# A change to a kernel

A Trainium2 kernel in raw Bass. Each change is traced through the code before it is run; then its result is given, and at the end why.

## The inputs

From the reference program:

~~~python
kernel_name = 'mk_seq_postln_d1_jaxref_r8_22b81a'
_drawn_inputs = setup_inputs
def setup_inputs(seed: int=0):
    np.random.seed(seed)
    _w = jnp.asarray
    def _L0_attn_setup():
        import jax, jax.numpy as jnp
        import numpy as np
        DIM = 512
        N_HEADS = 32
        N_KV_HEADS = 8
        HEAD_DIM = DIM // N_HEADS
        N_REP = N_HEADS // N_KV_HEADS
        ROPE_BASE = 500000.0
        B, S = (2, 256)
        def _rope_cos_sin(seq_len, head_dim):
            inv_freq = 1.0 / ROPE_BASE ** (jnp.arange(0, head_dim, 2, dtype=jnp.float32) / head_dim)
            t = jnp.arange(seq_len, dtype=jnp.float32)
            freqs = jnp.outer(t, inv_freq)
            return (jnp.cos(freqs), jnp.sin(freqs))
        def _apply_rope(x, cos, sin):
            half = x.shape[-1] // 2
            x1, x2 = (x[..., :half], x[..., half:])
            return jnp.concatenate([x1 * cos - x2 * sin, x2 * cos + x1 * sin], axis=-1)
        key = jax.random.key(seed)
        k1, k2, k3 = jax.random.split(key, 3)
        x = jax.random.normal(k1, (B, S, DIM), dtype=jnp.float32)
        qkv_out = (N_HEADS + 2 * N_KV_HEADS) * HEAD_DIM
        w_qkv = jax.random.normal(k2, (qkv_out, DIM), dtype=jnp.float32) * DIM ** (-0.5)
        w_o = jax.random.normal(k3, (DIM, DIM), dtype=jnp.float32) * DIM ** (-0.5)
        return {'x': x, 'w_qkv': w_qkv, 'w_o': w_o}
    _L0_attn_in = _L0_attn_setup()
    def _L0_ffn_setup():
        import jax, jax.numpy as jnp
        import numpy as np
        B, S, D, O, E, R = (4, 256, 512, 512, 8, 16)
        SCALING = 32.0 / 16.0
        MAX_THRESHOLD = 0.125
        key = jax.random.key(seed)
        ks = jax.random.split(key, 8)
        return {'x': jax.random.normal(ks[0], (B, S, D), jnp.float32), 'W_base': jax.random.normal(ks[1], (O, D), jnp.float32) * (1.0 / np.sqrt(D)), 'b_base': jax.random.normal(ks[2], (O,), jnp.float32) * 0.02, 'W_gate': jax.random.normal(ks[3], (E, D), jnp.float32) * (1.0 / np.sqrt(D)), 'W_thr': jax.random.normal(ks[4], (D,), jnp.float32) * (1.0 / np.sqrt(D)), 'b_thr': jax.random.normal(ks[5], (1,), jnp.float32) * 0.02, 'A_w': jax.random.normal(ks[6], (E, R, D), jnp.float32) * (1.0 / np.sqrt(D)), 'B_w': jax.random.normal(ks[7], (E, O, R), jnp.float32) * (1.0 / np.sqrt(R))}
    _L0_ffn_in = _L0_ffn_setup()
    _d = {'L0_attn_x': _L0_attn_in['x'], 'L0_attn_w_qkv': _L0_attn_in['w_qkv'], 'L0_attn_w_o': _L0_attn_in['w_o'], 'L0_ffn_W_base': _L0_ffn_in['W_base'], 'L0_ffn_b_base': _L0_ffn_in['b_base'], 'L0_ffn_W_gate': _L0_ffn_in['W_gate'], 'L0_ffn_W_thr': _L0_ffn_in['W_thr'], 'L0_ffn_b_thr': _L0_ffn_in['b_thr'], 'L0_ffn_A_w': _L0_ffn_in['A_w'], 'L0_ffn_B_w': _L0_ffn_in['B_w']}
    _x0 = _d['L0_attn_x']
    _d['L0_attn_x'] = jax.random.normal(jax.random.fold_in(jax.random.key(seed), 1), (4, 256, 512), dtype=_x0.dtype)
    del _x0
    return _d
def setup_inputs(seed=0):
    import zlib
    import numpy as np
    out = dict(_drawn_inputs(seed))
    spreads = {}
    factors = {'L0_ffn_b_base': 5.53}
    for name, (base, spread) in spreads.items():
        noise = np.random.default_rng([zlib.crc32(name.encode()), seed]).standard_normal(out[name].shape)
        drawn = base * np.exp(spread * noise) if base else spread * noise
        out[name] = jnp.asarray(drawn.astype(out[name].dtype))
    for name, factor in factors.items():
        out[name] = (out[name] * factor).astype(out[name].dtype)
    return out
~~~

## The kernel

This version passes the check below. Parts that the changes do not touch are left out, as marked.

~~~python
from contextlib import ExitStack
import math
import concourse.bass as bass
from concourse import mybir
F32 = mybir.dt.float32
F32R = mybir.dt.float32r
BF16 = mybir.dt.bfloat16
F16 = mybir.dt.float16
ALU = mybir.AluOpType
ACT = mybir.ActivationFunctionType
AX = mybir.AxisListType
P = 128
B, S, D = 4, 256, 512
NT = S // P
KC = D // P
G, R, DH = 8, 4, 16
H = G * R
QK = (R + 1) * P
QKV = QK + G * DH
E, LR = 8, 16
AG = E * LR + E + 2
EPS = 1e-5
SCALING = 2.0
MAX_THRESHOLD = 0.125
SCALE = 1.0 / math.sqrt(DH)
Q_PARTS = (0, 1, 0, 1, 2, 0)
K_PARTS = (0, 0, 1, 1, 0, 2)
ROWS = 16 * len(Q_PARTS)
PAIRS = G // 2
QUAD = 2 * DH
UNITS = B * G
PCOLS = R * S + R * P
MASKED = -1e37
WARM_UP = 56
WAIT_WARM = 12
PROBS = 3
GROUP = 2
GROUPS = G // GROUP
V_RING = 3
LAG_ST, LAG_PV = 4, 5
STEPS = UNITS + LAG_PV
PLAN = {
# ... lines 43 to 53 left out
HEAD = (("qkv", 1, 0), ("qkv", 1, 1))
EVACUATED = {0: HEAD[1:]}
SPLIT_STEP = {(1, 0): 0, (1, 1): 1, (1, 2): 2, (2, 0): 6, (2, 1): 7, (2, 2): 7, (3, 0): 14, (3, 1): 15, (3, 2): 18}
FILL_STEP = {1: 3, 2: 11, 3: 20}
CHUNK_STEP = (2, 3, 4, 5, 6, 7, 8, 9, 10, 12)
X_HIGH_STEP, X_LOW_STEP = 3, 6
KINDS = {"q": "qkv", "w": "wo", "y": "yT", "a": "adapt", "f": "ffn", "h": "hT"}
X_TOK_STEP = (11, 17, 25, 33)
def build(nc, xT, x, wqkv, wo, wb, ag, bw, bbase, bthr, tab, out):
    ctx = ExitStack()
    with ctx:
        def sb(name, shape, dt):
            return ctx.enter_context(nc.sbuf_tensor(name, shape, dt))
        def sem(name):
            return ctx.enter_context(nc.semaphore(name))
        raw = sb("raw", [P, 3 * QKV], F32)
        s_buf, y_buf = (raw[:, i * NT * D:(i + 1) * NT * D].rearrange("p (t d) -> p t d", t=NT) for i in range(2))
        h_w = raw[:, 2 * NT * D:2 * NT * D + NT * E * LR].rearrange("p (t n) -> p t n", t=NT)
# ... lines 72 to 101 left out
        mean_var = sb("mean_var", [P, NT, 2], F32)
        var_eps = sb("var_eps", [P, NT], F32)
        rstd = sb("rstd", [P, NT], F32)
# ... lines 105 to 115 left out
        late_hT = [spare_hi[:, 2 * KC * S + i * S:2 * KC * S + (i + 1) * S].rearrange("p (t q) -> p t q", t=NT)
                   for i in range(2)]
        ident = sb("ident", [P, P], F32)
# ... lines 119 to 123 left out
        half = sb("half", [P, NT], F32)
        score = [ctx.enter_context(nc.psum_tensor(f"score{i}", [P, 512], F32)) for i in range(2)]
        st = [ctx.enter_context(nc.psum_tensor(f"st{i}", [P, 512], F32)) for i in range(2)]
        o_ps = ctx.enter_context(nc.psum_tensor("o_ps", [P, 512], F32))
        accs = [ctx.enter_context(nc.psum_tensor(f"acc{i}", [P, 512], F32)) for i in range(2)]
        turn_ps = ctx.enter_context(nc.psum_tensor("turn", [P, 512], F32))
        raw_in = [sem(f"raw_in{i}") for i in range(3)]
        raw_hi = sem("raw_hi")
        raw_lo = sem("raw_lo")
        first_in = [sem(f"first_in{i}") for i in range(4)]
        xT_in, x_in, small_in, tab_in = sem("xT_in"), sem("x_in"), sem("small_in"), sem("tab_in")
        xT_hi_done, xT_lo_done = sem("xT_hi_done"), sem("xT_lo_done")
        consts, ones = sem("consts"), sem("ones")
        acc_full, acc_free, h_copied = sem("acc_full"), sem("acc_free"), sem("h_copied")
        turn_full, turn_free = sem("turn_full"), sem("turn_free")
        swap_done, rope_done, rest_done = sem("swap_done"), sem("rope_done"), sem("rest_done")
        v_step = sem("v_step")
        k_full, rest_first = sem("k_full"), sem("rest_first")
        part_done = [sem(f"part_done{i}") for i in range(3)]
        aug_in = [sem(f"aug_in{i}") for i in range(2)]
        max_in = [sem(f"max_in{i}") for i in range(2)]
        score_full, score_free = sem("score_full"), sem("score_free")
        st_full, exp_done, masked = sem("st_full"), sem("exp_done"), sem("masked")
        pv_done, o_read, attn_done, attn_hi, attn_lo = sem("pv_done"), sem("o_read"), sem("attn_done"), sem("attn_hi"), sem("attn_lo")
        turn_hi = sem("turn_hi")
        stat_done, rstd_done, ln_done, yb_done = sem("stat_done"), sem("rstd_done"), sem("ln_done"), sem("yb_done")
        gate_act, gate_dve, hw_done = sem("gate_act"), sem("gate_dve"), sem("hw_done")
        dve_chain, pool_chain = sem("dve_chain"), sem("pool_chain")
        stored = [sem(f"stored{i}") for i in range(NT)]
        def s_of(b):
            return late_s if b % 2 else s_buf
        def y_of(b):
            return late_y if b % 2 else y_buf
        def yT_of(b):
            return late_yT if b % 2 else (yT_hi, yT_lo)
        def hT_of(b):
            return late_hT if b % 2 else (hT_hi, hT_lo)
        LN, EVAC = ("wo", "ffn"), ("qkv", "wo", "ffn")
        ACC, TURN = ("qkv", "wo", "adapt", "ffn"), ("max", "yT", "hT")
        def pieces(j, late):
            found = []
            for word in PLAN.get(j, "|").split("|")[late].split():
                name, _, q = word.partition(".")
                found.append(((KINDS[name[0]], int(name[1]), int(name[2])), int(q) if q else None))
            return found
        def turns(j, late):
            now = [task for task, q in pieces(j, late) if q is None]
            if not late and j % GROUP == 0 and 0 < j <= UNITS:
                now.insert(0, ("max", (j - 1) // G, (j // GROUP - 1) % GROUPS))
            return now
        def dense_of(j):
            return [task for late in (False, True) for task, q in pieces(j, late) if q == 3]
        def evacuated(j):
            return [*EVACUATED.get(j, ()), *dense_of(j - 1)]
# ... lines 178 to 180 left out
        def nth(task, kinds):
            return sum(t[0] in kinds for t in order[:order.index(task)])
# ... lines 183 to 191 left out
        def bank(task):
            return banks[task]
        def value_bank(b):
            return bank(("qkv", b, 2)) if b else st[1]
        def last_user(task):
            users = [t for t in begun if banks[t] is banks[task]]
            i = users.index(task)
            return users[i - 1] if i else None
# ... lines 200 to 208 left out
        def held(n):
            if n < first_chunks:
                place = (raw[:, 0:2 * S], raw[:, 2 * S:4 * S], raw[:, 4 * S:8 * S], x_tok[:, :, :].rearrange("p t d -> p (t d)"))[n]
                return place.rearrange("p (k n) -> p k n", n=S)
            return raw[:, slot(n) * QKV:slot(n) * QKV + chunks[n][1]]
        def slot(n):
            return (n - first_chunks) % 3
        def landed(n):
            return first_in[n] if n < first_chunks else raw_in[slot(n)]
        def arrived(n):
            return 16 if n < first_chunks else 16 * ((n - first_chunks) // 3 + 1)
        def turned_pair(n):
            if n == 0 or n > 2:
                return swapped[:, :], roped_cos[:, :]
            return prob[:, n - 1, 0:2 * S], prob[:, n - 1, 2 * S:4 * S]
        chunk_step = {n: CHUNK_STEP[n - first_chunks] for n in range(first_chunks, len(chunks))}
        def copies(b):
            return 2 * len(Q_PARTS) * (b // 2 + 1) + (Q_PARTS.count(0) if b % 2 == 0 else 0)
        block = ctx.enter_context(nc.Block())
        @block.sync
        def _(sp):
            def load_chunk(n):
                if n >= first_chunks:
                    sp.wait_ge(raw_lo, max(n - 2, first_chunks))
                sp.dma_start(held(n), chunks[n][0]).then_inc(landed(n), 16)
            def load_xT(b):
                if b:
                    sp.wait_ge(xT_lo_done, b)
                sp.dma_start(xT_raw[:, :, :], xT[b]).then_inc(xT_in, 16)
            def fill_aug(b, kinds):
                i = b % 2
                if b >= 2:
                    sp.wait_ge(st_full, 3 * G * (b - 1))
                for n in kinds:
                    sp.wait_ge(part_done[n], 3 * (b + 1))
                    for s in range(len(Q_PARTS)):
                        if Q_PARTS[s] == n:
# ... lines 246 to 250 left out
            def fill_first(tasks, kinds):
                heads = slice(2 * tasks[0], 2 * tasks[-1] + 2)
                for n in kinds:
                    sp.wait_ge(part_done[n], 3 if n == 2 else tasks[-1] + 1)
                    for s in range(len(Q_PARTS)):
                        if Q_PARTS[s] == n:
                            q = q_aug[0][s:ROWS:len(Q_PARTS), :, :].rearrange("p (g r) t -> p g r t", r=R)
                            sp.dma_start(q[:, :, heads, :], part[n][:, heads, :]).then_inc(aug_in[0], 16)
            def fill_max(b, k):
                n = GROUPS * b + k
                sp.wait_ge(turn_free, nth(("max", b, k), TURN) + 1)
                for c in range(2):
                    sp.dma_start(q_aug[b % 2][ROWS + c:ROWS + c + 1, GROUP * R * k:GROUP * R * (k + 1), :],
                                 m_part[c][:, :]).then_inc(max_in[n % 2], 16)
            load_xT(0)
            for n in range(first_chunks):
                load_chunk(n)
            sp.dma_start(tables[:, :, :], tab).then_inc(tab_in, 16)
            load_xT(1)
            sp.dma_start(b_row[:, :], bbase).then_inc(small_in, 16)
            sp.dma_start(b_thr[:, :], bthr).then_inc(small_in, 16)
            fill_first((0,), (0,))
            load_xT(2)
            fill_first((1,), (0,))
            fill_first((0, 1), (1,))
            fill_first((0, 1), (2,))
            sp.dma_start(k_aug[0][K_PARTS.index(2):ROWS:len(K_PARTS), :, :], part[2][:, R, :]).then_inc(aug_in[0], 16)
            def store(b, t):
                sp.wait_ge(ln_done, nth(("ffn", b, t), LN) + 1)
                sp.dma_start(out[b][:, t, :], s_of(b)[:, t, :]).then_inc(stored[t], 16)
            for j in range(STEPS):
                for n in chunk_step:
                    if chunk_step[n] == j + 1:
                        load_chunk(n)
                if j == 0:
                    load_xT(3)
                for b in range(B):
                    if j == X_TOK_STEP[b]:
                        if b:
                            sp.wait_ge(acc_free, nth(("wo", b - 1, 1), EVAC) + 1)
                        sp.dma_start(x_tok[:, :, :], x[b]).then_inc(x_in, 16)
                for kind, b, t in turns(j, False):
                    if kind == "max":
                        fill_max(b, t)
                for b in range(1, B):
                    if j == FILL_STEP[b]:
                        fill_aug(b, (0,))
                    if j == FILL_STEP[b] + 1:
                        fill_aug(b, (1, 2))
                for kind, b, t in dense_of(j - 2):
                    if kind == "ffn":
                        store(b, t)
            for kind, b, t in dense_of(STEPS - 1) + dense_of(STEPS):
                if kind == "ffn":
                    store(b, t)
            for t in range(NT):
                sp.wait_ge(stored[t], 16 * B)
        @block.tensor
        def _(pe):
            def take(task, kinds, full, free):
                n = nth(task, kinds)
                if n:
                    pe.wait_ge(free, n)
            def three(dst, a_hi, a_lo, b_hi, b_lo, first, last):
                pe.matmul(dst, a_hi, b_hi, start=first, stop=False)
                pe.matmul(dst, a_hi, b_lo, start=False, stop=False)
                return pe.matmul(dst, a_lo, b_hi, start=False, stop=last)
            def bank_free(task):
                owner = last_user(task)
                if owner is None:
                    if task in tail:
                        pe.wait_ge(score_free, 3 * UNITS)
                elif owner[0] == "adapt":
                    pe.wait_ge(h_copied, owner[1] + 1)
                else:
                    pe.wait_ge(acc_free, nth(owner, EVAC) + 1)
            def dense_quarter(task, q):
                kind, b, t = task
# ... lines 329 to 355 left out
                elif kind == "adapt":
                    tt = q // 2
                    pe.wait_ge(turn_free, nth(("yT", b, tt), TURN) + 1)
                    for k in (2 * (q % 2), 2 * (q % 2) + 1):
                        if b == 0 and q == 0:
# ... lines 361 to 363 left out
                else:
# ... lines 365 to 372 left out
                    else:
                        if q == 0:
                            pe.wait_ge(turn_free, nth(("yT", b, t), TURN) + 1)
                        last = three(acc[:, :], yT_of(b)[0][:, t, q, :], yT_of(b)[1][:, t, q, :], wb_hi[:, q, :], wb_lo[:, q, :],
                                     q == 0, False)
                    if kind == "ffn" and q == KC - 1 and b < B - 1:
                        pe.wait_ge(turn_free, nth(("hT", b, t), TURN) + 1)
                        last = three(acc[:, :], hT_of(b)[0][:, t, :], hT_of(b)[1][:, t, :], bw_hi[:, :], bw_lo[:, :], False, True)
                if q == 3 and not (kind == "ffn" and b == B - 1):
                    last.then_inc(acc_full, 1)
            def adapters(t):
                pe.wait_ge(turn_free, nth(("hT", B - 1, t), TURN) + 1)
                three(bank(("ffn", B - 1, t))[:, :], late_hT[0][:, t, :], late_hT[1][:, t, :], bw_hi[:, :], bw_lo[:, :],
                      False, True).then_inc(acc_full, 1)
# ... lines 387 to 440 left out
                        last = pe.matmul(o_ps[QUAD * r:QUAD * (r + 1), odd * S + kb * P:(odd + 1) * S],
                                         v_one[:, b % V_RING, kb, g, :], (late if kb else early)[:, r, :],
                                         start=(not odd and kb == 0), stop=True, skip_group_check=True)
                last.then_inc(pv_done, 1)
            def max_turn(b, k):
                take(("max", b, k), TURN, turn_full, turn_free)
                pe.wait_ge(score_free, 3 * GROUP * (GROUPS * b + k + 1))
                pe.transpose(turn_ps[0:NT * GROUP * R, 0:P], neg_max[:, (GROUPS * b + k) % 2, :, :].rearrange("p h t -> p (h t)"),
                             ident[:, :]).then_inc(turn_full, 1)
            def turn_rows(task, src, ready, count):
                take(task, TURN, turn_full, turn_free)
                pe.wait_ge(ready, count)
                for k in range(KC):
                    last = pe.transpose(turn_ps[:, k * P:(k + 1) * P], src[:, k * P:(k + 1) * P], ident[:, :])
                last.then_inc(turn_full, 1)
            def turn(task):
                kind, b, t = task
                if kind == "max":
                    max_turn(b, t)
                if kind == "yT":
                    turn_rows(task, y_of(b)[:, t, :], ln_done, nth(("wo", b, t), LN) + 1)
                if kind == "hT":
                    take(task, TURN, turn_full, turn_free)
                    pe.wait_ge(hw_done, b + 1)
                    pe.transpose(turn_ps[:, 0:P], h_w[:, t, :], ident[:, :]).then_inc(turn_full, 1)
            def dense(j, late):
                for task, q in pieces(j, late):
                    if q is None:
                        turn(task)
                    else:
                        dense_quarter(task, q)
            pe.wait_ge(consts, 2)
            for _ in range(WARM_UP):
                pe.matmul(score[0][:, 0:P], ident_b[:, :], ident_b[:, :], start=True, stop=True)
            for i in range(3):
                for q in range(4):
                    dense_quarter(("qkv", 0, i), q)
            for task in HEAD:
                for q in range(4):
                    dense_quarter(task, q)
            for q in range(2):
                dense_quarter(("qkv", 1, 2), q)
            for _ in range(WAIT_WARM):
                pe.matmul(score[1][:, 0:P], ident_b[:, :], ident_b[:, :], start=True, stop=True)
            for j in range(STEPS):
                first, second, third = j < UNITS, 0 <= j - LAG_ST < UNITS, 0 <= j - LAG_PV < UNITS
                if second:
# ... lines 488 to 507 left out
        def _(act):
            def high(n):
                act.wait_ge(landed(n), arrived(n))
                _, _, hi, _, scale = chunks[n]
                act.activation(hi, held(n), ACT.Copy, scale=scale).then_inc(raw_hi, 1)
            def x_high(b):
                act.wait_ge(xT_in, 16 * (b + 1))
                if b == 2:
                    act.wait_ge(acc_full, nth(("qkv", 0, 2), ACC) + 1)
                act.activation(x_home[b][0], xT_raw[:, :, :], ACT.Copy).then_inc(xT_hi_done, 1)
            def value_copy(b):
                acc = value_bank(b)
                act.wait_ge(acc_full, nth(("qkv", b, 2), ACC) + 1)
                if b >= V_RING:
                    act.wait_ge(pv_done, G * (b - V_RING + 1))
                if b == 0:
                    act.wait_ge(consts, 5)
                act.activation(v_one[:, b % V_RING, :, :, 0:DH].rearrange("p t g d -> p (t g) d"),
                               acc[:, S:2 * S].rearrange("p (n d) -> p n d", d=DH), ACT.Copy).then_inc(v_step, 1)
            def qkv(b, i):
                acc = bank(("qkv", b, i))
# ... lines 529 to 536 left out
                swapped = turned_pair(n)[0]
                act.activation(swapped[0:64, 0:w], acc[64:128, 0:w], ACT.Copy).then_inc(swap_done, 1)
                act.activation(swapped[64:128, 0:w], acc[0:64, 0:w], ACT.Copy).then_inc(swap_done, 1)
                if i == 2 and b:
                    value_copy(b)
            def exps(u, n):
                i = u % PROBS
                if u >= PROBS and n == 0:
                    act.wait_ge(pv_done, u - PROBS + 1)
                use = 3 * u + n
                act.wait_ge(st_full, use + 1)
                act.activation(prob[:, i, n * 512:(n + 1) * 512], st[use % 2][:, :], ACT.Exp, scale=SCALE).then_inc(exp_done, 1)
            def attn_high(n):
                b, pair = divmod(n, PAIRS)
                act.wait_ge(attn_done, n + 1)
                if n == PAIRS:
                    act.wait_ge(acc_full, nth(("qkv", 1, 2), ACC) + 1)
                if b >= 2 and pair == 0:
                    act.wait_ge(acc_full, nth(("wo", b - 2, NT - 1), ACC) + 1)
                act.activation(aT_hi[:, b % 2, pair, :], attn[:, n % 2, :], ACT.Copy).then_inc(attn_hi, 1)
            def turned(task):
                kind, b, t = task
                act.wait_ge(turn_full, nth(task, TURN) + 1)
                if b == 0:
                    act.wait_ge(acc_full, nth(("qkv", 3, 2), ACC) + 1)
                if b >= 2:
                    act.wait_ge(acc_full, nth(("ffn", b - 2, t), ACC) + 1)
                act.activation(yT_of(b)[0][:, t, :, :].rearrange("p k q -> p (k q)"), turn_ps[:, :], ACT.Copy).then_inc(turn_hi, 1)
            def h_turned(task):
                kind, b, t = task
                act.wait_ge(turn_full, nth(task, TURN) + 1)
                if b >= 2:
                    act.wait_ge(acc_full, nth(("ffn", b - 2, t), ACC) + 1)
                act.activation(hT_of(b)[0][:, t, :], turn_ps[:, 0:P], ACT.Copy).then_inc(turn_hi, 1)
            def adapt(task):
                kind, b, t = task
                act.wait_ge(acc_full, nth(task, ACC) + 1)
                if b:
                    act.wait_ge(hw_done, b)
                act.activation(h_raw[:, :, :], bank(task)[:, :].rearrange("p (t n) -> p t n", t=NT)[:, :, 0:AG],
                               ACT.Copy).then_inc(h_copied, 1)
            def normalize(n, src, dst, t):
                act.wait_ge(rstd_done, n + 1)
                act.activation(dst, src, ACT.Identity, bias=shift[:, t:t + 1],
                               scale=rstd[:, t:t + 1]).then_inc(ln_done, 1)
            def turn(task):
                if task[0] == "yT":
                    turned(task)
                if task[0] == "hT":
                    h_turned(task)
            def gate(b):
                act.wait_ge(gate_dve, b + 1)
                if b == 0:
                    act.wait_ge(consts, 4)
                for t in range(NT):
                    act.activation(gate_e[:, t, :], h_raw[:, t, E * LR:E * LR + E], ACT.Exp, bias=neg_top[:, t:t + 1],
                                   accum_out=gate_c[:, 0, t:t + 1]).then_inc(gate_act, 1)
                act.activation(gate_c[:, 1, :], h_raw[:, :, AG - 2], ACT.Exp, scale=-1.0,
                               bias=b_thr[:, 0:1]).then_inc(gate_act, 1)
            def tiles_of(i):
                return slice(2 * i, min(2 * i + 2, R + 1))
            def split_first(b, i):
                act.wait_ge(rope_done, 3 * b + i + 1)
                if b:
                    act.wait_ge(aug_in[(b - 1) % 2], 16 * copies(b - 1))
                act.activation(part[0][:, tiles_of(i), :], qk[:, tiles_of(i), :], ACT.Copy).then_inc(part_done[0], 1)
            def split_second(b, i):
                if b == 0 and i == 0:
                    act.wait_ge(rest_first, 1)
                else:
                    act.wait_ge(rest_done, 3 * b + i)
                act.activation(part[1][:, tiles_of(i), :], qk[:, tiles_of(i), :], ACT.Copy).then_inc(part_done[1], 1)
            x_high(0)
            for n in range(first_chunks):
# ... lines 611 to 614 left out
            split_first(0, 0)
            qkv(0, 2)
            split_first(0, 1)
            split_second(0, 0)
            split_first(0, 2)
            split_second(0, 1)
            split_second(0, 2)
            for n in (0, 1):
                act.wait_ge(part_done[n], 3)
                for s in range(len(K_PARTS)):
                    if K_PARTS[s] == n:
                        act.dma_start(k_aug[0][s:ROWS:len(K_PARTS), :, :], part[n][:, R, :]).then_inc(aug_in[0], 16)
            qkv(1, 0)
            value_copy(0)
            x_high(2)
            def layer_norm(task):
                kind, b, t = task
                if kind == "wo":
                    normalize(nth(task, LN), s_of(b)[:, t, :], y_of(b)[:, t, :], t)
                if kind == "ffn":
                    normalize(nth(task, LN), y_of(b)[:, t, :], s_of(b)[:, t, :], t)
            for j in range(STEPS):
                second = 0 <= j - LAG_ST < UNITS
                if second:
                    exps(j - LAG_ST, 0)
                    exps(j - LAG_ST, 1)
                for task in dense_of(j - 2):
                    layer_norm(task)
                if second:
                    exps(j - LAG_ST, 2)
                for task in turns(j, False):
                    turn(task)
                for kind, b, t in evacuated(j):
                    if kind == "qkv":
                        qkv(b, t)
                    if kind == "adapt":
                        adapt((kind, b, t))
                if j < STEPS - 1 and 0 <= j - LAG_PV - 1 and (j - LAG_PV - 1) % 2:
                    attn_high((j - LAG_PV - 1) // 2)
                for b in range(1, B):
                    for i in range(3):
                        if SPLIT_STEP[b, i] == j - 1:
                            split_second(b, i)
                for b in range(1, B):
                    for i in range(3):
                        if SPLIT_STEP[b, i] == j:
                            split_first(b, i)
                for kind, b, t in dense_of(j - 1):
                    if kind == "adapt":
                        gate(b)
                if j == STEPS - 1:
                    attn_high((j - LAG_PV) // 2)
                for n in chunk_step:
                    if chunk_step[n] == j:
                        high(n)
                if j == X_HIGH_STEP:
                    x_high(3)
            b = B - 1
            turn(("hT", b - 1, 0))
            layer_norm(("wo", b, 0))
            turn(("yT", b, 0))
            turn(("hT", b - 1, 1))
            layer_norm(("wo", b, 1))
            turn(("yT", b, 1))
            layer_norm(("ffn", b - 1, 0))
            adapt(("adapt", b, 0))
            gate(b)
            turn(("hT", b, 0))
            turn(("hT", b, 1))
            layer_norm(("ffn", b - 1, 1))
            layer_norm(("ffn", b, 0))
            layer_norm(("ffn", b, 1))
        @block.vector
        def _(dve):
            links = [0]
            def link(ins):
                links[0] += 1
                ins.then_inc(dve_chain, 1)
                dve.wait_ge(dve_chain, links[0])
            def low(n):
                dve.wait_ge(raw_hi, n + 1)
                _, _, hi, lo, scale = chunks[n]
                dve.scalar_tensor_tensor(lo, held(n), scale, hi.bitcast(F32), ALU.mult,
                                         ALU.subtract).then_inc(raw_lo, 1)
            def x_low(b):
                dve.wait_ge(xT_hi_done, b + 1)
                dve.tensor_tensor(x_home[b][1], xT_raw[:, :, :], x_home[b][0].bitcast(F32),
                                  ALU.subtract).then_inc(xT_lo_done, 1)
            def qkv(b, i):
                n = 3 * b + i
                acc = bank(("qkv", b, i))
                if n == 2:
                    dve.wait_ge(k_full, 1)
# ... lines 708 to 722 left out
            def maximum(u, i):
                b, g = divmod(u, G)
                n = u // GROUP
                if u % GROUP == 0 and i == 0 and n >= 2:
                    dve.wait_ge(turn_full, nth(("max", (n - 2) // GROUPS, (n - 2) % GROUPS), TURN) + 1)
                t, first, heads = ((0, 0, 4), (1, 0, 2), (1, 2, 2))[i]
                use = 3 * u + i
# ... lines 730 to 734 left out
            def max_parts(b, k):
                n = GROUPS * b + k
                dve.wait_ge(turn_full, nth(("max", b, k), TURN) + 1)
                if n:
                    dve.wait_ge(max_in[(n - 1) % 2], 32 * ((n - 1) // 2 + 1))
                src = turn_ps[0:NT * GROUP * R, 0:P]
                link(dve.tensor_copy(m_part[0][:, :], src))
                dve.tensor_tensor(m_part[1][:, :], src, m_part[0][:, :], ALU.subtract).then_inc(turn_free, 1)
            def normalize(n):
                dve.wait_ge(pv_done, 2 * n + 2)
                dve.transpose(o_turn[:, :, :, :].rearrange("p o k c -> p (o k c)"), o_ps[:, :]).then_inc(o_read, 1)
                dve.wait_ge(o_read, n + 1)
                link(dve.reciprocal(o_inv[:, :, :], o_turn[:, :, :, DH]))
                o_norm = o_turn[:, 0, :, :]
                link(dve.tensor_tensor(o_norm.rearrange("p k (o d) -> p k o d", o=2), o_turn[:, :, :, 0:DH].rearrange("p o k d -> p k o d"),
                                       o_inv[:, :, :].rearrange("p o k -> p k o").unsqueeze(3).broadcast_to(
                                           [P, S // QUAD, 2, DH]), ALU.mult))
                if n >= 2:
                    dve.wait_ge(attn_lo, n - 1)
                dve.transpose(attn[:, n % 2, :], o_norm.rearrange("p k c -> p (k c)")).then_inc(attn_done, 1)
            def turned(task):
                kind, b, t = task
                dve.wait_ge(turn_hi, nth(task, ("yT", "hT")) + 1)
                if kind == "hT":
                    hi, lo, src = hT_of(b)[0][:, t, :], hT_of(b)[1][:, t, :], turn_ps[:, 0:P]
                else:
                    hi, lo = (x_[:, t, :, :].rearrange("p k q -> p (k q)") for x_ in yT_of(b))
                    src = turn_ps[:, :]
                dve.tensor_tensor(lo, src, hi.bitcast(F32), ALU.subtract).then_inc(turn_free, 1)
            def residual(task):
                kind, b, t = task
                dve.wait_ge(acc_full, nth(task, ACC) + 1)
                if nth(task, LN) >= 2:
                    dve.wait_ge(ln_done, nth(task, LN) - 1)
                if kind == "wo":
                    dve.wait_ge(x_in, 16 * (b + 1))
                    if b >= 2:
                        dve.wait_ge(stored[t], 16 * (b - 1))
                    res, dst = x_tok[:, t, :], s_of(b)[:, t, :]
                else:
                    dve.wait_ge(yb_done, NT * b + t + 1)
                    res, dst = s_of(b)[:, t, :], y_of(b)[:, t, :]
                dve.tensor_tensor(dst, bank(task)[:, :], res, ALU.add).then_inc(acc_free, 1)
            def moments(task):
                kind, b, t = task
                dve.wait_ge(acc_free, nth(task, EVAC) + 1)
                link(dve.bn_stats(stats[:, t, :], (s_of(b) if kind == "wo" else y_of(b))[:, t, :]))
                dve.bn_aggr(mean_var[:, t, :], stats[:, t, :]).then_inc(stat_done, 1)
            def chained(ins):
                links[0] += 1
                ins.then_inc(dve_chain, 1)
            def after_chained():
                dve.wait_ge(dve_chain, links[0])
            wide = [P, NT, E]
            def gate_top(b):
                dve.wait_ge(h_copied, b + 1)
                dve.tensor_reduce(neg_top[:, :], h_raw[:, :, E * LR:E * LR + E], AX.X, ALU.max,
                                  negate=True).then_inc(gate_dve, 1)
            def gate_one(b):
                dve.wait_ge(gate_act, 3 * (b + 1))
                chained(dve.tensor_scalar(gate_c[:, 1, :], gate_c[:, 1, :], 1.0, None, ALU.add))
            def gate_inverse(b):
                after_chained()
                link(dve.reciprocal(gate_r[:, :, :], gate_c[:, :, :]))
                dve.tensor_scalar(gate_t[:, :], gate_r[:, 1, :], MAX_THRESHOLD, None, ALU.mult)
                chained(dve.tensor_tensor(gate_w[:, :, :], gate_e[:, :, :],
                                          gate_r[:, 0, :].unsqueeze(2).broadcast_to(wide), ALU.mult))
            def gate_threshold(b):
                after_chained()
                link(dve.tensor_tensor(gate_w[:, :, :], gate_w[:, :, :],
                                       gate_t[:, :].unsqueeze(2).broadcast_to(wide), ALU.subtract))
                chained(dve.tensor_scalar(gate_w[:, :, :], gate_w[:, :, :], 0.0, None, ALU.max))
            def gate_sum(b):
                after_chained()
                link(dve.tensor_reduce(w_sum[:, :], gate_w[:, :, :], AX.X, ALU.add))
                chained(dve.scalar_tensor_tensor(w_sum[:, :], w_sum[:, :], 0.0, w_sum[:, :], ALU.is_equal, ALU.add))
            def gate_weights(b):
                after_chained()
                link(dve.reciprocal(w_inv[:, :], w_sum[:, :]))
                link(dve.tensor_tensor(gate_w[:, :, :], gate_w[:, :, :],
                                       w_inv[:, :].unsqueeze(2).broadcast_to(wide), ALU.mult))
                if b:
                    dve.wait_ge(turn_full, nth(("hT", b - 1, NT - 1), TURN) + 1)
                for t in range(NT):
                    ins = dve.tensor_tensor(h_w[:, t, :].rearrange("p (e r) -> p e r", e=E),
                                            h_raw[:, t, 0:E * LR].rearrange("p (e r) -> p e r", e=E),
                                            gate_w[:, t, :].unsqueeze(2).broadcast_to([P, E, LR]), ALU.mult)
                ins.then_inc(hw_done, 1)
            def turn(task):
                if task[0] == "max":
                    max_parts(task[1], task[2])
                else:
                    turned(task)
            def rotate(i):
                tiles = 2 if i < 2 else 1
                sin = tables[:, 1:2, :].broadcast_to([P, tiles, S])
                swapped = turned_pair(i)[0]
                swap = swapped[:, 0:tiles * S].rearrange("p (i t) -> p i t", i=tiles)
                chained(dve.tensor_tensor(swap, swap, sin, ALU.mult))
            def rotate_add(i):
                tiles = 2 if i < 2 else 1
                swapped, roped_cos = turned_pair(i)
                after_chained()
                dve.tensor_tensor(qk[:, 2 * i:2 * i + tiles, :].rearrange("p i t -> p (i t)"), roped_cos[:, 0:tiles * S],
                                  swapped[:, 0:tiles * S], ALU.add).then_inc(rope_done, 1)
            def split_first(i):
                c = slice(2 * i, min(2 * i + 2, R + 1))
                dve.wait_ge(part_done[0], i + 1)
                dve.tensor_tensor(qk[:, c, :], qk[:, c, :], part[0][:, c, :], ALU.subtract).then_inc(rest_done, 1)
            def split_second(i):
                c = slice(2 * i, min(2 * i + 2, R + 1))
                dve.wait_ge(part_done[1], i + 1)
                dve.wait_ge(rest_done, i)
                dve.tensor_tensor(part[2][:, c, :], qk[:, c, :], part[1][:, c, :], ALU.subtract).then_inc(part_done[2], 1)
            for i in range(2):
                dve.memset(k_aug[i][ROWS:ROWS + 2, :, :], 1.0).then_inc(ones, 1)
            x_low(0)
            for n in range(first_chunks):
                low(n)
            qkv(0, 0)
            rotate(0)
            rotate_add(0)
            qkv(0, 1)
            rotate(1)
            rotate_add(1)
            qkv(0, 2)
            rotate(2)
            rotate_add(2)
            split_first(1)
            split_first(2)
            split_second(1)
            split_second(2)
            qkv(1, 0)
            def statistics(task):
                residual(task)
                moments(task)
            for j in range(STEPS):
                first = j < UNITS
                gates = [b for kind, b, t in dense_of(j - 1) if kind == "adapt"]
                if first:
                    maximum(j, 0)
                    maximum(j, 1)
                for task in turns(j, False):
                    if task[0] == "max":
                        turn(task)
                if j >= UNITS and (j - LAG_PV) % 2 and j < STEPS - 1:
                    normalize((j - LAG_PV) // 2)
                for b in gates:
                    gate_top(b)
                for task in dense_of(j - 1):
                    if task[0] in LN:
                        statistics(task)
                for task in turns(j, False):
                    if task[0] == "hT":
                        turn(task)
                if first:
                    maximum(j, 2)
                for task in turns(j, False):
# ... lines 893 to 907 left out
                    normalize((j - LAG_PV) // 2)
                for kind, b, t in dense_of(j - 2):
                    if kind == "adapt":
                        gate_sum(b)
                        gate_weights(b)
            b = B - 1
            gate_sum(b - 1)
            gate_weights(b - 1)
            statistics(("wo", b, 0))
            turn(("hT", b - 1, 0))
            statistics(("wo", b, 1))
            turn(("yT", b, 0))
            turn(("hT", b - 1, 1))
            turn(("yT", b, 1))
            statistics(("ffn", b - 1, 0))
            gate_top(b)
            gate_one(b)
            gate_inverse(b)
            gate_threshold(b)
            gate_sum(b)
            gate_weights(b)
            residual(("ffn", b - 1, 1))
            turn(("hT", b, 0))
            turn(("hT", b, 1))
            moments(("ffn", b - 1, 1))
            statistics(("ffn", b, 0))
            statistics(("ffn", b, 1))
        @block.gpsimd
        def _(pool):
            links = [0]
            def link(ins):
                links[0] += 1
                ins.then_inc(pool_chain, 1)
                pool.wait_ge(pool_chain, links[0])
            link(pool.memset(ident[:, :], 1.0))
            link(pool.memset(mask_b[:, :], 0.0))
            link(pool.memset(ident_b[:, :], 1.0))
            diagonal = dict(compare_op=ALU.is_equal, fill=0.0, base=0, pattern=[[-1, P]], channel_multiplier=1)
            pool.affine_select(out=ident[:, :], in_=ident[:, :], **diagonal).then_inc(consts, 1)
            pool.affine_select(out=ident_b[:, :], in_=ident_b[:, :], **diagonal).then_inc(consts, 1)
            pool.affine_select(out=mask_b[:, :], in_=mask_b[:, :], compare_op=ALU.is_ge, fill=MASKED, base=0,
                               pattern=[[-1, P]], channel_multiplier=1).then_inc(consts, 1)
            pool.memset(half[:, :], -0.5)
            pool.memset(v_one[:, :, :, :, :], 1.0).then_inc(consts, 1)
            pool.wait_ge(small_in, 32)
            pool.tensor_scalar(b_thr[:, :], b_thr[:, :], -1.0, 0.0, ALU.mult, ALU.add).then_inc(consts, 1)
            def qkv(b, i):
                n = 3 * b + i
                tiles = 2 if i < 2 else 1
# ... lines 957 to 964 left out
                pool.tensor_tensor(qk[:, 2 * i:2 * i + tiles, :].rearrange("p i t -> p (i t)"), roped_cos[:, 0:w],
                                   swapped[:, 0:w], ALU.add).then_inc(rope_done, 1)
            def split_first(b, i):
                c = slice(2 * i, min(2 * i + 2, R + 1))
                pool.wait_ge(part_done[0], 3 * b + i + 1)
                pool.tensor_tensor(qk[:, c, :], qk[:, c, :], part[0][:, c, :],
                                   ALU.subtract).then_inc(rest_done if b else rest_first, 1)
            def x_low(b):
                pool.wait_ge(xT_hi_done, b + 1)
                pool.tensor_tensor(x_home[b][1], xT_raw[:, :, :], x_home[b][0].bitcast(F32),
                                   ALU.subtract).then_inc(xT_lo_done, 1)
            def split_second(b, i):
                c = slice(2 * i, min(2 * i + 2, R + 1))
                pool.wait_ge(part_done[1], 3 * b + i + 1)
                if b == 0:
                    pool.wait_ge(rest_first, 1)
                else:
                    pool.wait_ge(rest_done, 3 * b + i)
                pool.tensor_tensor(part[2][:, c, :], qk[:, c, :], part[1][:, c, :], ALU.subtract).then_inc(part_done[2], 1)
            def mask(u):
                i = u % PROBS
                for c, width in ((0, S), (R * S, P)):
                    pool.wait_ge(exp_done, 3 * u + (3 if c else 2))
                    v = prob[:, i, c:c + R * width].rearrange("p (r q) -> p r q", r=R)[:, :, 0:P]
                    pool.affine_select(out=v, in_=v, compare_op=ALU.is_ge, fill=0.0, base=0,
                                       pattern=[[0, R], [1, P]], channel_multiplier=-1).then_inc(masked, 1)
            def attn_low(n):
                b, pair = divmod(n, PAIRS)
                pool.wait_ge(attn_hi, n + 1)
                pool.tensor_tensor(aT_lo[:, b % 2, pair, :], attn[:, n % 2, :], aT_hi[:, b % 2, pair, :].bitcast(F32),
                                   ALU.subtract).then_inc(attn_lo, 1)
            def inverse_deviation(n, t):
                pool.wait_ge(stat_done, n + 1)
                link(pool.tensor_scalar(var_eps[:, t:t + 1], mean_var[:, t, 1:2], EPS, 0.0, ALU.add, ALU.add))
                link(pool.tensor_tensor(rstd[:, t:t + 1], var_eps[:, t:t + 1], half[:, t:t + 1], ALU.pow))
                pool.tensor_scalar(shift[:, t:t + 1], mean_var[:, t, 0:1], rstd[:, t:t + 1], -1.0, ALU.mult,
                                   ALU.mult).then_inc(rstd_done, 1)
            x_low(1)
            split_first(0, 0)
# ... lines 1004 to 1006 left out
            def add_bias(b, t):
                pool.wait_ge(ln_done, nth(("wo", b, t), LN) + 1)
                pool.tensor_tensor(s_of(b)[:, t, :], y_of(b)[:, t, :], b_row[:, :], ALU.add).then_inc(yb_done, 1)
            for j in range(STEPS):
                if 0 <= j - LAG_ST < UNITS:
# ... lines 1012 to 1019 left out
                        qkv(b, t)
                for b in range(1, B):
                    for i in range(3):
                        if SPLIT_STEP[b, i] == j - 1:
                            split_second(b, i)
                for b in range(1, B):
                    for i in range(3):
                        if SPLIT_STEP[b, i] == j:
                            split_first(b, i)
                for task in dense_of(j - 1):
                    if task[0] in LN:
                        inverse_deviation(nth(task, LN), task[2])
                if j == STEPS - 1:
                    attn_low((j - LAG_PV) // 2)
            b = B - 1
            for t in range(NT):
                inverse_deviation(nth(("wo", b, t), LN), t)
            add_bias(b, 0)
            inverse_deviation(nth(("ffn", b - 1, 0), LN), 0)
            add_bias(b, 1)
            inverse_deviation(nth(("ffn", b - 1, 1), LN), 1)
            for t in range(NT):
                inverse_deviation(nth(("ffn", b, t), LN), t)
def kernel(L0_attn_x, L0_attn_w_qkv, L0_attn_w_o, L0_ffn_W_base, L0_ffn_b_base, L0_ffn_W_gate, L0_ffn_W_thr,
           L0_ffn_b_thr, L0_ffn_A_w, L0_ffn_B_w):
    import numpy as np
    import concourse.bacc as bacc
    from concourse.bass_utils import run_bass_kernel_spmd
    x = np.asarray(L0_attn_x)
    half_, freq, group = np.meshgrid(np.arange(2), np.arange(DH // 2), np.arange(G), indexing="ij")
    within = half_ * (DH // 2) + freq
    cols = [((R * group + r) * DH + within).ravel() for r in range(R)]
    cols += [(H * DH + group * DH + within).ravel(), np.arange(H * DH + G * DH, H * DH + 2 * G * DH)]
    cols = np.concatenate(cols)
    def chunked(w):
        return np.ascontiguousarray(w.T.reshape(KC, P, w.shape[0]).transpose(1, 0, 2))
    a_w = np.asarray(L0_ffn_A_w).reshape(E * LR, D)
    adapter = np.concatenate([a_w, np.asarray(L0_ffn_W_gate), np.asarray(L0_ffn_W_thr)[None],
                              np.zeros((1, D), np.float32)])
    quad, odd, dim = np.meshgrid(np.arange(R), np.arange(2), np.arange(DH), indexing="ij")
    rows = np.concatenate([((R * (2 * pair + odd) + quad) * DH + dim).ravel() for pair in range(PAIRS)])
    inv_freq = (1.0 / 500000.0 ** (np.arange(0, DH, 2, dtype=np.float32) / np.float32(DH))).astype(np.float32)
    angle = np.outer(np.arange(S, dtype=np.float32), inv_freq).astype(np.float32)
    cos, sin = np.cos(angle), np.sin(angle)
    f = freq.ravel()
    sign = np.where(half_.ravel() == 0, -1.0, 1.0).astype(np.float32)
    tab = np.stack([cos[:, f].T, sin[:, f].T * sign[:, None]], axis=1).astype(np.float32)
    arrays = {
        "xT": np.ascontiguousarray(x.reshape(B, S, KC, P).transpose(0, 3, 2, 1)),
        "x": np.ascontiguousarray(x),
        "wqkv": chunked(np.asarray(L0_attn_w_qkv)[cols]),
        "wo": chunked(np.asarray(L0_attn_w_o)[:, rows]),
        "wb": chunked(np.asarray(L0_ffn_W_base)),
        "ag": chunked(adapter).reshape(P, KC * AG),
        "bw": np.ascontiguousarray(np.asarray(L0_ffn_B_w).transpose(0, 2, 1).reshape(E * LR, D)),
        "bbase": np.ascontiguousarray(np.broadcast_to(np.asarray(L0_ffn_b_base), (P, D))),
        "bthr": np.ascontiguousarray(np.broadcast_to(np.asarray(L0_ffn_b_thr), (P, 1))),
        "tab": np.ascontiguousarray(tab),
    }
    nc = bacc.Bacc("TRN2", target_bir_lowering=False, num_devices=1)
    aps = {n: nc.dram_tensor(f"in_{n}", a.shape, mybir.dt.from_np(a.dtype), kind="ExternalInput").ap()
           for n, a in arrays.items()}
    out = nc.dram_tensor("out", (B, S, D), F32, kind="ExternalOutput").ap()
    by_row = "b (t p) d -> b p t d"
    build(nc, aps["xT"], aps["x"].rearrange(by_row, p=P), aps["wqkv"], aps["wo"], aps["wb"], aps["ag"], aps["bw"],
          aps["bbase"], aps["bthr"], aps["tab"], out.rearrange(by_row, p=P))
    r = run_bass_kernel_spmd(nc, [{f"in_{n}": a for n, a in arrays.items()}], core_ids=[0])
    return r.results[0]["out"]
~~~

## The check

Each version is built for the chip and then run in the instruction-level simulator with its race detector on. The run must end, and the outputs must be finite and agree with the reference within bounds. A version can fail by a data race, a semaphore race, a deadlock, NaN or inf, wrong values, a read of memory that it has not written, or a refusal by the build. The simulator fills memory that was never written with NaN and refuses most reads of bytes that still belong to an earlier tile.

## Change 1, to the kernel above

~~~diff
--- before.py
+++ after.py
@@ -148,6 +148,7 @@
         turn_hi = sem("turn_hi")
         stat_done, rstd_done, ln_done, yb_done = sem("stat_done"), sem("rstd_done"), sem("ln_done"), sem("yb_done")
         gate_act, gate_dve, hw_done = sem("gate_act"), sem("gate_dve"), sem("hw_done")
+        var_done, last_done = sem("var_done"), sem("last_done")
         dve_chain, pool_chain = sem("dve_chain"), sem("pool_chain")
         stored = [sem(f"stored{i}") for i in range(NT)]
         def s_of(b):
@@ -301,10 +302,12 @@
                     if kind == "ffn":
                         store(b, t)
             for kind, b, t in dense_of(STEPS - 1) + dense_of(STEPS):
-                if kind == "ffn":
+                if kind == "ffn" and (b, t) != (B - 1, 1):
                     store(b, t)
-            for t in range(NT):
-                sp.wait_ge(stored[t], 16 * B)
+            sp.wait_ge(last_done, 1)
+            sp.dma_start(out[B - 1][:, 1, 0:S], s_of(B - 1)[:, 1, 0:S]).then_inc(stored[1], 16)
+            sp.wait_ge(stored[0], 16 * B)
+            sp.wait_ge(stored[1], 16 * (B + 1))
         @block.tensor
         def _(pe):
             def take(task, kinds, full, free):
@@ -459,10 +462,12 @@
                     max_turn(b, t)
                 if kind == "yT":
                     turn_rows(task, y_of(b)[:, t, :], ln_done, nth(("wo", b, t), LN) + 1)
-                if kind == "hT":
+                if kind == "hT" and (b, t) != (B - 1, 1):
                     take(task, TURN, turn_full, turn_free)
                     pe.wait_ge(hw_done, b + 1)
                     pe.transpose(turn_ps[:, 0:P], h_w[:, t, :], ident[:, :]).then_inc(turn_full, 1)
+                if kind == "hT" and (b, t) == (B - 1, 1):
+                    pe.transpose(turn_ps[:, P:2 * P], h_w[:, t, :], ident[:, :]).then_inc(turn_full, 1)
             def dense(j, late):
                 for task, q in pieces(j, late):
                     if q is None:
@@ -633,6 +638,9 @@
                     normalize(nth(task, LN), s_of(b)[:, t, :], y_of(b)[:, t, :], t)
                 if kind == "ffn":
                     normalize(nth(task, LN), y_of(b)[:, t, :], s_of(b)[:, t, :], t)
+            def last_h_turned():
+                act.wait_ge(turn_full, nth(("hT", B - 1, 1), TURN) + 1)
+                act.activation(late_hT[0][:, :, :].rearrange("p t q -> p (t q)"), turn_ps[:, 0:2 * P], ACT.Copy).then_inc(turn_hi, 2)
             for j in range(STEPS):
                 second = 0 <= j - LAG_ST < UNITS
                 if second:
@@ -676,14 +684,14 @@
             turn(("hT", b - 1, 1))
             layer_norm(("wo", b, 1))
             turn(("yT", b, 1))
-            layer_norm(("ffn", b - 1, 0))
             adapt(("adapt", b, 0))
             gate(b)
-            turn(("hT", b, 0))
-            turn(("hT", b, 1))
+            layer_norm(("ffn", b - 1, 0))
+            last_h_turned()
             layer_norm(("ffn", b - 1, 1))
             layer_norm(("ffn", b, 0))
-            layer_norm(("ffn", b, 1))
+            act.wait_ge(last_done, 2)
+            act.dma_start(out[b][:, 1, S:D], s_of(b)[:, 1, S:D]).then_inc(stored[1], 16)
         @block.vector
         def _(dve):
             links = [0]
@@ -868,6 +876,20 @@
             def statistics(task):
                 residual(task)
                 moments(task)
+            def last_h_low():
+                dve.wait_ge(turn_hi, nth(("hT", B - 1, 1), ("yT", "hT")) + 1)
+                hi, lo = (x_[:, :, :].rearrange("p t q -> p (t q)") for x_ in late_hT)
+                dve.tensor_tensor(lo, turn_ps[:, 0:2 * P], hi.bitcast(F32), ALU.subtract).then_inc(turn_free, 2)
+            def variance(task):
+                n, t = nth(task, LN), task[2]
+                dve.wait_ge(stat_done, n + 1)
+                dve.tensor_scalar(var_eps[:, t:t + 1], mean_var[:, t, 1:2], EPS, 0.0, ALU.add, ALU.add).then_inc(var_done, 1)
+            def last_normalize(task):
+                kind, b, t = task
+                dve.wait_ge(rstd_done, nth(task, LN) + 1)
+                for c in (slice(0, S), slice(S, D)):
+                    dve.tensor_scalar(s_of(b)[:, t, c], y_of(b)[:, t, c], mean_var[:, t, 0:1], rstd[:, t:t + 1], ALU.subtract,
+                                      ALU.mult).then_inc(last_done, 1)
             for j in range(STEPS):
                 first = j < UNITS
                 gates = [b for kind, b, t in dense_of(j - 1) if kind == "adapt"]
@@ -926,12 +948,12 @@
             gate_threshold(b)
             gate_sum(b)
             gate_weights(b)
-            residual(("ffn", b - 1, 1))
-            turn(("hT", b, 0))
-            turn(("hT", b, 1))
-            moments(("ffn", b - 1, 1))
+            statistics(("ffn", b - 1, 1))
+            last_h_low()
             statistics(("ffn", b, 0))
             statistics(("ffn", b, 1))
+            variance(("ffn", b, 1))
+            last_normalize(("ffn", b, 1))
         @block.gpsimd
         def _(pool):
             links = [0]
@@ -1038,8 +1060,9 @@
             inverse_deviation(nth(("ffn", b - 1, 0), LN), 0)
             add_bias(b, 1)
             inverse_deviation(nth(("ffn", b - 1, 1), LN), 1)
-            for t in range(NT):
-                inverse_deviation(nth(("ffn", b, t), LN), t)
+            inverse_deviation(nth(("ffn", b, 0), LN), 0)
+            pool.wait_ge(var_done, 1)
+            pool.tensor_tensor(rstd[:, 1:2], var_eps[:, 1:2], half[:, 1:2], ALU.pow).then_inc(rstd_done, 1)
 def kernel(L0_attn_x, L0_attn_w_qkv, L0_attn_w_o, L0_ffn_W_base, L0_ffn_b_base, L0_ffn_W_gate, L0_ffn_W_thr,
            L0_ffn_b_thr, L0_ffn_A_w, L0_ffn_B_w):
     import numpy as np
~~~

### Trace

1. Hunks in order.
 - New semaphores `var_done` and `last_done`.
 - SP: skips `store(3, 1)`, stores columns 0:256 after `last_done` 1, and waits `stored[0]` 64 and `stored[1]` 80.
 - PE: `("hT",3,1)` goes to `turn_ps[:, P:2*P]` with no `take` and no `hw_done` wait.
 - ACT: adds `last_h_turned` (256 columns, `turn_hi` +2), moves `layer_norm(("ffn",2,0))` behind `gate(3)`, drops the last layer norm, and starts a DMA of columns 256:512.
 - DVE: adds `last_h_low` (`turn_free` +2), `variance` and `last_normalize`. `statistics(("ffn",2,1))` now runs whole, before the turn.
 - Pool: the last `inverse_deviation` becomes one `pow` after `var_done`.

2. Stored counts. `stored[1]` gets 16 from each of (0,1), (1,1) and (2,1), which is 48, plus 16 from SP and 16 from ACT, which is 80 = 16*(4+1). `stored[0]` gets 4*16 = 64. Both DMAs of tile (3,1) count on one semaphore. Could a wait be met early by the wrong one? The only intermediate waits are in `residual`, 16 for b=2 and 32 for b=3. The two new DMAs come after DVE has passed both. The store of (2,1) needs ffn(2,1) normalised, and `residual(("wo",3,1))` precedes that residual on DVE. The final wait needs the whole sum, so no partial count meets it.

3. PE turn. Does `("hT",3,1)` overwrite a bank still being read? `("hT",3,0)` just before it in the turn order did `take`, so `turn_free` had counted every earlier turn, and the queue is in order. `pe.wait_ge(hw_done, 4)` there also covers `h_w[:, 1, :]`, because the increment sits on the t=1 instruction of `gate_weights`. Columns 0:128 and 128:256 lie in one bank (512 fp32). A reader in the bank during the second transpose would be a collision. ACT waits `turn_full` at `nth(("hT",3,1))+1`, so it reads after both, and DVE waits for ACT's `turn_hi`. Closed.

4. Counts of `turn_hi` and `turn_free`. With m = `nth(("hT",3,0), ("yT","hT"))`, ACT lifts `turn_hi` from m to m+2, and DVE waits for m+2. `turn_free` goes from n to n+2. `adapters(0)` waits n+1 and `adapters(1)` n+2, so both pass together. Would PE reach the second transpose before `adapters(0)`? The calls in the PE tail are left out, so this stays open. If `adapters(0)` came first, PE would wait for a `turn_free` that needs `("hT",3,1)`. The printed ACT and DVE tails turned both tiles back to back, which suits the safe order. The increment of 2 on a compute instruction is new beside the printed ones of 1. The Trainium skill's overview says compute semaphores increment by 1, but `then_inc` takes the amount as an argument.

5. Removed ACT wait. `h_turned` waited for `acc_full` of ffn(1,t) before overwriting `late_hT`. Who orders it now? `adapt(("adapt",3,0))` earlier on ACT waits for a later `acc_full` count. The `turn_full` wait also follows those matmuls, which the Trainium skill's TensorE page says complete in program order. `late_hT[1]` is written by DVE after `turn_hi`, behind the same chain. Shapes agree: `p t q` merges to 256 columns, source `turn_ps[:, 0:256]`. DVE takes one PSUM and one SBUF input, which is legal.

6. ACT reordering. Can `gate(3)` ahead of `layer_norm(("ffn",2,0))` deadlock? `gate` needs `gate_dve` 4, from `gate_top(3)` after `statistics(("ffn",2,0))`. In LN order, wo(3,0), wo(3,1), ffn(2,0), ffn(2,1), ffn(3,0), ffn(3,1) are 10 to 15. The residual of 12 waits `ln_done` 11, which is wo(3,0), already issued. `adapt` waits `hw_done` 3, given by `gate_weights(2)` at the head of the DVE tail. `statistics` of 13 waits `ln_done` 12, which is wo(3,1), before `adapt` on ACT. DVE then reaches `last_h_low`, after ACT's `last_h_turned`; that needs PE's transposes and `hw_done` 4, already given by DVE. No cycle among the printed lines.

7. Slot reuse under the later normalisation. ffn(2,0) reads `rstd` and `shift` column 0 later than before. Column 0 is rewritten for index 14, whose residual waits `ln_done` 13, which is ffn(2,0) finished. Column 1 is rewritten for index 15, whose residual waits 14, which is ffn(2,1) finished. The holds suffice.

8. New variance chain. `variance` waits `stat_done` 16, so `bn_aggr` has landed, and writes `var_eps[:, 1:2]`. Its previous reader, Pool's `pow` for ffn(2,1), ended before `rstd_done` 14, which ACT awaited before raising `ln_done` to 14. Pool waits `var_done` and writes `rstd[:, 1:2]`, whose last reader was that same ACT instruction. `rstd_done` then is 16, which DVE awaits. Could 16 arrive without this write? All increments come from Pool, one per LN task, so 16 needs every one. Pool `pow` with `half` is the operation already in `inverse_deviation`.

9. Last normalisation. It reads `y_of(3)[:, 1, c]`, landed because `moments` waited `acc_free`, and writes `s_of(3)[:, 1, c]`. That buffer's earlier readers are the residual on DVE (awaited through `acc_free`) and the store of (1,1), awaited before the wo(3,1) residual. (y − mean)·rstd equals the old y·rstd + shift. Both scalars are fp32 `[P,1]`.

10. Stores. SP waits `last_done` 1 for half 0:256; ACT waits 2 for 256:512. Both increments come from DVE in order, so 1 means the first half is written. The halves cover 512 columns without overlap. `ln_done` now ends at 15; its only wait for 16 was the skipped `store(3, 1)`.

11. Weighing. Every printed access is ordered and every count adds up. The riskiest new access is the transpose of `("hT",3,1)` without its own wait, closed by the `take` and `hw_done` waits of `("hT",3,0)`. What remains is the unseen order of `adapters(0)` in the PE tail, a possible deadlock, and the increment of 2. The forecast is a pass.

Verdict before the run: it passes the check (chance of passing: 82 in 100).

### Result

The version passed the check.

## Why change 1 passed

A near version failed with a semaphore race:

~~~text
SemaphoreRace: DVE (I-3585) increments semaphore 148:ln_done from 15 to 16 and is not ordered after SP (I-217)'s wait for it >= 15, which can be met by Activation (I-2791) (incremented it to 15) and also by this update: on hardware the wait may pass after either.
~~~

From that version to this one:

~~~diff
--- before.py
+++ after.py
@@ -149,5 +149,5 @@
         stat_done, rstd_done, ln_done, yb_done = sem("stat_done"), sem("rstd_done"), sem("ln_done"), sem("yb_done")
         gate_act, gate_dve, hw_done = sem("gate_act"), sem("gate_dve"), sem("hw_done")
-        var_done = sem("var_done")
+        var_done, last_done = sem("var_done"), sem("last_done")
         dve_chain, pool_chain = sem("dve_chain"), sem("pool_chain")
         stored = [sem(f"stored{i}") for i in range(NT)]
@@ -303,8 +303,10 @@
                         store(b, t)
             for kind, b, t in dense_of(STEPS - 1) + dense_of(STEPS):
-                if kind == "ffn":
+                if kind == "ffn" and (b, t) != (B - 1, 1):
                     store(b, t)
-            for t in range(NT):
-                sp.wait_ge(stored[t], 16 * B)
+            sp.wait_ge(last_done, 1)
+            sp.dma_start(out[B - 1][:, 1, 0:S], s_of(B - 1)[:, 1, 0:S]).then_inc(stored[1], 16)
+            sp.wait_ge(stored[0], 16 * B)
+            sp.wait_ge(stored[1], 16 * (B + 1))
         @block.tensor
         def _(pe):
@@ -689,4 +691,6 @@
             layer_norm(("ffn", b - 1, 1))
             layer_norm(("ffn", b, 0))
+            act.wait_ge(last_done, 2)
+            act.dma_start(out[b][:, 1, S:D], s_of(b)[:, 1, S:D]).then_inc(stored[1], 16)
         @block.vector
         def _(dve):
@@ -884,6 +888,7 @@
                 kind, b, t = task
                 dve.wait_ge(rstd_done, nth(task, LN) + 1)
-                dve.tensor_scalar(s_of(b)[:, t, :], y_of(b)[:, t, :], mean_var[:, t, 0:1], rstd[:, t:t + 1], ALU.subtract,
-                                  ALU.mult).then_inc(ln_done, 1)
+                for c in (slice(0, S), slice(S, D)):
+                    dve.tensor_scalar(s_of(b)[:, t, c], y_of(b)[:, t, c], mean_var[:, t, 0:1], rstd[:, t:t + 1], ALU.subtract,
+                                      ALU.mult).then_inc(last_done, 1)
             for j in range(STEPS):
                 first = j < UNITS
~~~

The easiest place to break is the count that releases the last stores. In this version `ln_done` is raised by ACT alone: its last increment, to 15, is `layer_norm(("ffn", b, 0))`. The last tile, normalised on DVE, counts on its own semaphore through `.then_inc(last_done, 1)`.

The near version put `.then_inc(ln_done, 1)` on DVE's `last_normalize`. SP's wait for 15, likely in `store(3, 0)`, was meant for ACT's normalisation of (3,0). DVE does not wait for that: `residual(("ffn", 3, 1))` waits only `ln_done` 14, and `rstd_done` 16 comes from Pool. So DVE's increment could supply the fifteenth count and release the store before ACT had written `s_of(3)[:, 0, :]`. The message states the rule: the increment "is not ordered after" the wait, which "can be met by" either update.

With `last_done`, DVE is the only incrementer and works in program order. SP's wait for 1 guards columns 0:256 and ACT's wait for 2 guards 256:512. Both half stores do share `stored[1]`, from two queues, but the one wait after them is `16 * (B + 1)` = 80, the sum of all five stores, so no subset meets it. The earlier waits, 16 and 32 in `residual`, are passed before either half store starts.

The trace in hindsight. The forecast was right. Step 10 decided it, with step 2: DVE alone raises `last_done`, `ln_done` ends at 15, and 80 on `stored[1]` needs all five stores. The trace did not say why DVE had to leave `ln_done`, namely that nothing orders it behind ACT's fifteenth increment or behind SP's wait for 15; step 11 placed the greatest risk at the second `hT` transpose instead.

One sentence of step 9 is incomplete: the earlier readers of `s_of(3)[:, 1, :]` also include `bn_stats` on DVE and ACT's normalisation of wo(3,1). The first is ordered on DVE itself and the second by the wait for `ln_done` 14 in `residual(("ffn", 3, 1))`, so its conclusion stands. Step 4 rested on left-out PE tail lines and left two doubts open: a deadlock if `adapters(0)` preceded the second transpose, and an increment of 2 on a compute instruction. The run ended with right values, so the built order does not deadlock and the simulator accepts the increment; the chip's handling of it is not run.

To carry over. When the last piece of work moves to another engine, check whether its increment on the old semaphore is ordered behind the other engine's increments or behind the waits for them; if it is behind neither, an earlier wait can be met by the wrong one, which a semaphore raised by the new engine alone avoids.
